# A change to a kernel

A Trainium2 kernel in raw Bass. Each change is traced through the code before it is run; then its result is given, and at the end why.

## The inputs

From the reference program:

~~~python
kernel_name = 'mk_sandwich_d4_jaxref_r8_8b810b'
~~~

The reference program's inputs, by name, type and shape:

~~~text
L0_attn_x: float32 [8, 256, 128]
L0_attn_W_in: float32 [128, 416]
L0_attn_conv_k: float32 [4, 1, 160]
L0_attn_theta: float32 [1, 1, 32, 4, 8]
L0_attn_decay_slopes: float32 [28]
L0_attn_anchor_slopes: float32 [4]
L0_attn_score_scale: float32 [32]
L0_attn_W_re: float32 [4, 4]
L0_attn_W_im: float32 [4, 4]
L0_attn_norm_scale: float32 [8]
L0_attn_W_out: float32 [128, 128]
L0_ffn_w1: float32 [8, 512, 128]
L0_ffn_w2: float32 [8, 128, 256]
L0_ffn_router_w: float32 [8, 128]
L1_attn_Wqkv: float32 [384, 128]
L1_attn_bqkv: float32 [384]
L1_attn_Wout: float32 [128, 128]
L1_attn_bout: float32 [128]
L1_ffn_Wr: float32 [8, 128]
L1_ffn_W1: float32 [8, 128, 512]
L1_ffn_b1: float32 [8, 512]
L1_ffn_W2: float32 [8, 512, 128]
L1_ffn_b2: float32 [8, 128]
L2_attn_W_attn: float32 [128, 384]
L2_attn_W_proj: float32 [128, 128]
L2_ffn_ln1_weight: float32 [128]
L2_ffn_ln1_bias: float32 [128]
L2_ffn_ln2_weight: float32 [128]
L2_ffn_ln2_bias: float32 [128]
L2_ffn_qkv_weight: float32 [192, 128]
L2_ffn_proj_weight: float32 [128, 128]
L2_ffn_router_weight: float32 [128, 8]
L2_ffn_moe_w1: float32 [8, 128, 256]
L2_ffn_moe_w2: float32 [8, 256, 128]
L3_attn_Wc_down: float32 [128, 64]
L3_attn_Wq_up: float32 [64, 128]
L3_attn_Wkv_up: float32 [64, 16]
L3_attn_Wc_proj: float32 [128, 128]
L3_ffn_w_gate: float32 [16, 128]
L3_ffn_w1_e: float32 [16, 64, 128]
L3_ffn_w3_e: float32 [16, 64, 128]
L3_ffn_w2_e: float32 [16, 128, 64]
L3_ffn_w1_s: float32 [128, 128]
L3_ffn_w3_s: float32 [128, 128]
L3_ffn_w2_s: float32 [128, 128]
~~~

## The kernel

This version passes the check below. Parts that the changes do not touch are left out, as marked.

~~~python
from contextlib import ExitStack
import numpy as np
import concourse.bass as bass
from concourse import mybir
ALU = mybir.AluOpType
ACT = mybir.ActivationFunctionType
AX = mybir.AxisListType
F32 = mybir.dt.float32
BF16 = mybir.dt.bfloat16
POOL_GROUPS = 3
P = 128
NB, L = 8, 256
T = L // P
D = 128
EPS = 1e-5
(L0_ATTN, L0_FFN, L1_ATTN, L1_FFN, L2_ATTN, L2_FFN, L3_ATTN, L3_FFN) = range(8)
# ... lines 17 to 24 left out
NH, HD = 16, 8
# ... lines 26 to 61 left out
PACKS_BF = {"cbf": Pack([("ident", P), ("mask_q", 384), ("mask_k", 384), ("before", P), ("ones", P)])}
def block_program(nc, x, packs, packs_bf, out):
    ctx = ExitStack()
    with ctx:
        def sb(name, shape, dt=F32):
            return ctx.enter_context(nc.sbuf_tensor(name, shape, dt))
        def sem(name):
            return ctx.enter_context(nc.semaphore(name))
        W = {n: sb("w_" + n, [P, pk.width]) for n, pk in PACKS.items()}
        W["cbf"] = sb("w_cbf", [P, PACKS_BF["cbf"].width], BF16)
        def w(pack, name):
            a, n = (PACKS.get(pack) or PACKS_BF[pack]).at[name]
            return W[pack][:, a:a + n]
        X = sb("X", [P, NB * T, D])
        H1 = sb("H1", [P, NB * T, D])
        h = sb("h", [P, T, D])
        hT = sb("hT", [P, L])
        hN = sb("hN", [P, L])
        hst, hmv, hve, hrs = (sb("hst", [P, T, 6]), sb("hmv", [P, T, 2]), sb("hve", [P, T]), sb("hrs", [P, T]))
        tst, tmv, tve, trs = (sb("tst", [P, T, 6]), sb("tmv", [P, T, 2]), sb("tve", [P, T]), sb("trs", [P, T]))
        tn = sb("tn", [P, T, D])
        mhalf = sb("mhalf", [P, T])
        eps = sb("eps", [P, T])
        warm_t = sb("warm_t", [P, 1])
        half_pi = sb("half_pi", [P, 1])
        one_c = sb("one_c", [P, 1])
        hundredth = sb("hundredth", [P, 1])
        wkc, wsc = sb("wkc", [P, TAPS, D]), sb("wsc", [P, TAPS, D])
        wab = sb("wab", [P, 2, P])
        wtmp = sb("wtmp", [P, 2, P])
        coef = sb("coef", [P, 2, P])
        wA, wB = sb("wA", [P, NM, D]), sb("wB", [P, NM, D])
        slope = sb("slope", [P, 4])
        logw = sb("logw", [P, L])
        theta = sb("theta", [P, NM])
        carry = sb("carry", [P, CHUNK_M, L])
        la, pw, den = sb("la", [P, L]), sb("pw", [P, L]), sb("den", [P, L])
        inv, arg, yT = sb("inv", [P, L]), sb("arg", [P, L]), sb("yT", [P, L])
        cb = sb("cb", [P, CHUNKS, CHUNK_M, L])
        sbuf = sb("sbuf", [P, CHUNKS, CHUNK_M, L])
        qf, kf, vf = (sb("qf", [P, T * NH, HD]), sb("kf", [P, T * NH, HD]), sb("vf", [P, T * NH, HD]))
# ... lines 103 to 109 stand in the diff
        PG8 = W["l0f"][:, 8 * 384:16 * 384].rearrange("p (h c) -> p h c", h=8)
        CB4 = cb[:].rearrange("p c m t -> p c (m t)")
        flat2 = sbuf[:].rearrange("p c m t -> p (c m t)")
        wide2 = W["l0f"][:, 8 * 2 * L:8 * 2 * L + L * NH // 2].bitcast(BF16).rearrange("p (s b q) -> p s b q", s=2, q=L)
        QTs, KTs = (QT[:], wide2[:, 0]), (KT[:], wide2[:, 1])
        QSs = (QS[:], flat2[:, 0:T * NH * SLOT // 2].bitcast(BF16).rearrange("p (n s) -> p n s", s=SLOT))
        VAs = (VA[:], flat2[:, T * NH * VW:2 * T * NH * VW].rearrange("p (t a w) -> p t a w", t=T, a=NH))
        vfs = (vf[:], PT[:, 0, 0:T * NH * HD].rearrange("p (n d) -> p n d", d=HD))
        def relu_slot(hh):
            return (PT if hh % 8 < 4 else CB4)[:, hh % 4, 0:384]
        rsum = sb("rsum", [P, T, NH])
        osb = sb("osb", [P, T, D])
        oT = sb("oT", [P, L])
        latT = sb("latT", [64, L])
        cbf_f = PT[:].rearrange("p a b -> p (a b)")
        cwx = PT[:].rearrange("p a b -> p (a b)").rearrange("p (t e f) -> p t e f", t=T, e=E16)
        sg, y = sb("sg", [P, 2, 2 * L]), sb("y", [P, 2, 2 * L])
        OT = sg[:].rearrange("p a b -> p (a b)")
        acc = sb("acc", [P, T, D])
        lg, ex = sb("lg", [P, T, E16]), sb("ex", [P, T, E16])
        gmx, gsm = sb("gmx", [P, T]), sb("gsm", [P, T])
        gtb, eqb = sb("gtb", [P, T, E16 * E16]), sb("eqb", [P, T, E16 * E16])
        rank = sb("rank", [P, T, E16])
        cw, cwn = sb("cw", [P, T, E16]), sb("cwn", [P, T, E16])
        hilo = sb("hilo", [P, 4, T * NG, 2])
        gsc, gal = sb("gsc", [P, T, NG]), sb("gal", [P, T, NG])
        msk = sb("msk", [P, T, E16])
        mbf, cum = sb("mbf", [P, T, E8], BF16), sb("cum", [P, E8], BF16)
        cum1 = sb("cum1", [P, E8], BF16)
        xst, xmv, xve, xrs = (sb("xst", [P, T, 6]), sb("xmv", [P, T, 2]), sb("xve", [P, T]), sb("xrs", [P, T]))
        nst, nmv, nve, nrs = (sb("nst", [P, T, 6]), sb("nmv", [P, T, 2]), sb("nve", [P, T]), sb("nrs", [P, T]))
        n1, n1T = sb("n1", [P, T, D]), sb("n1T", [P, L])
        q2 = sb("q2", [P, T, NG, 4, HD])
        KC, VC = sb("KC", [P, T, NG, NB, HD]), sb("VC", [P, T, NG, HD, NB])
        prod = PT[:].rearrange("p a b -> p (a b)").rearrange("p (a b) -> p a b", a=T * NG)
        sc2 = sb("sc2", [P, T * NH, NB])
        ex2 = sb("ex2", [P, T * NH, NB])
        mx2, sm2 = sb("mx2", [P, T * NH]), sb("sm2", [P, T * NH])
        ao, aoT = sb("ao", [P, T * NH, HD]), sb("aoT", [P, L])
        PS = ctx.enter_context(nc.psum_tensor("PS", [P, 8, 512], F32))
        PSB = PS[:].bitcast(BF16)
        Y = PS[:, 6, 0:L].rearrange("p (t d) -> p t d", t=T)
        TR = PS[:, 7, 0:L]
        GATES = {l: PS[:, b, o:o + T * E16].rearrange("p (t e) -> p t e", t=T)
                 for l, b, o in ((L0_FFN, 6, 0), (L1_FFN, 4, 0), (L2_FFN, 6, 0), (L3_FFN, 7, L))}
        HEAD_AT = {L0_FFN: 2, L1_FFN: 1, L3_FFN: 1}
        ROUTE_AT = {L0_FFN: 3, L1_FFN: 2, L3_FFN: 1}
        EXP_AT = {L0_FFN: 4, L1_FFN: 1, L3_FFN: 1}
        x_rest = sem("x_rest")
        x_in, w_in, wb_in, st_out = sem("x_in"), {n: sem("in_" + n) for n in PACKS}, sem("in_cbf"), sem("st_out")
        consts, cbf_ready, second_sets = sem("consts"), sem("cbf_ready"), sem("second_sets")
        hd_stat, hd_rstd, hd_h, hd_tr, hd_hT = (sem("hd_" + n) for n in ("stat", "rstd", "h", "tr", "hT"))
        tl_stat, tl_rstd = sem("tl_stat"), sem("tl_rstd")
        y_ready, x_done = sem("y_ready"), sem("x_done")
        a_w, a_soft, a_z, a_lg, a_p, a_u, a_red, a_trig, a_pp, a_ab, a_pr, a_sum, a_arg, a_yT = (
# ... lines 165 to 171 stand in the diff
        m_xst, m_xrs, m_st, m_rs, m_n1, m_tr, m_n1T, m_qkv, m_sc, m_ex, m_ao, m_aT, m_aTs, m_y = (
            sem("m_" + n) for n in "xst xrs st rs n1 tr n1T qkv sc ex ao aT aTs y".split())
        run = RUN
        order = {l: n for n, l in enumerate(run)}
        head0, k = {}, 0
        for n, l in enumerate(run):
            if n == 0 or run[n - 1] == L2_FFN:
                k += 1
            head0[l] = k - 1
            k += NB
        tail0, k = {}, 0
        for l in run:
            tail0[l] = k
            k += NB
        tails = k
        res0 = {l: NB * n for n, l in enumerate([a for a in run if a in (L0_ATTN, L1_ATTN, L2_ATTN, L3_ATTN)])}
        EARLY = 2
        AHEAD = 3
        FIRST_HALF = {L1_ATTN: 2, L3_ATTN: 2}
        COPIES = {L1_ATTN: 4, L3_ATTN: 3}
        LOADS = {L1_ATTN: 2, L3_ATTN: 1}
        KEY_HEADS = {L1_ATTN: NH, L3_ATTN: 1}
        def iterations(engine, one):
            one(-1, 1)
            one(0, 0)
            with engine.Fori(0, 2) as j:
                one(j * 2 + 1, 1)
                one(j * 2 + 2, 0)
            for i in range(5, NB + 1):
                one(i, i % 2)
        def within(i, u_off):
            return not isinstance(i, int) or 0 <= i + u_off < NB
        def split_keys(engine, l):
            nk = KEY_HEADS[l]
            kn = slice(0, T * NH, NH) if nk == 1 else slice(0, T * NH)
            cur, dst = kf[:, 0:T * nk], KS[:].rearrange("p n (s d) -> p n s d", d=HD)[:, kn]
            three = cur.unsqueeze(2).to_broadcast([P, T * nk, 3, HD])
            engine.tensor_copy(dst[:, :, 0:3, :], three)
            engine.drain()
            engine.tensor_tensor(cur, cur, dst[:, :, 0, :], ALU.subtract)
            engine.drain()
            engine.tensor_copy(dst[:, :, 3:6, :], three)
# ... lines 214 to 219 left out
            engine.sem_inc(AT[l]["ks"], 1)
        def split_queries(engine, l, par):
# ... lines 222 to 231 left out
            engine.sem_inc(AT[l]["qs"], 1)
# ... lines 233 to 247 left out
        def _(sp):
            xt = x.rearrange("b (t p) d -> p (b t) d", p=P)
            first = 2 * T
            sp.dma_start(X[:, 0:first, :], xt[:, 0:first, :]).then_inc(x_in, 16)
            for n in PACKS:
                sp.dma_start(W[n][:], packs[n]).then_inc(w_in[n], 16)
                if n == "l0a":
                    sp.dma_start(X[:, first:, :], xt[:, first:, :]).then_inc(x_rest, 16)
                    sp.dma_start(cbf_f[:, 0:PACKS_BF["cbf"].width], packs_bf["cbf"]).then_inc(wb_in, 16)
# ... lines 257 to 259 left out
            sp.dma_start(yt[:, 0:early_tiles, :], X[:, 0:early_tiles, :]).then_inc(st_out, 16)
            sp.wait_ge(x_done, 1 + tails)
            sp.dma_start(yt[:, early_tiles:, :], X[:, early_tiles:, :]).then_inc(st_out, 16)
            sp.wait_ge(st_out, 32)
        @block.gpsimd
        def _(pool):
            def rstd(stat, ready, count, mv, ve, rs):
                pool.wait_ge(stat, count)
                pool.tensor_tensor(ve[:], mv[:, :, 1], eps[:], ALU.add)
# ... lines 269 to 291 left out
            for l in run:
                if own_head(l):
                    head_rstd(head0[l] + 1)
                if l in (L1_ATTN, L3_ATTN):
                    a, nk = AT[l], KEY_HEADS[l]
                    if l == L1_ATTN:
# ... lines 298 to 304 left out
                    def values_for(u, par):
                        pool.wait_ge(a["ld"], (u + 1) * LOADS[l])
                        if not isinstance(u, int) or u >= 2:
                            pool.wait_ge(a["pv"], (u - 1) * QUADS)
                        pool.sem_inc(a["pl"], 1)
                        pool.tensor_copy(VAs[par][:, :, 0:nk, 0:HD],
                                         vfs[par][:, 0:T * nk].rearrange("p (t a) d -> p t a d", t=T)).then_inc(a["va"], 1)
                    def one(i, par):
                        if within(i, 1):
                            values_for(i + 1, 1 - par)
                        if within(i, 2):
                            pool.wait_ge(a["ld"], (i + 3) * LOADS[l])
                            pool.wait_ge(a["tr"], (i + 2) * COPIES[l])
                            pool.sem_inc(a["pl"], 1)
                            split_keys(pool, l)
                            head_rstd(i + (head0[l] + 4))
                            if not isinstance(i, int) or i >= 0:
                                pool.wait_ge(a["mtr"], 2 * i + 2)
                            pool.sem_inc(a["pl"], 1)
# ... lines 324 to 329 left out
                if l == L2_ATTN:
                    def squares(u):
                        for n, hh in enumerate(range(3, NH, 4)):
                            pool.wait_ge(AT[l]["pt"], u * NH + (hh + 1))
                            pg, pt = PG8[:, hh % 8], relu_slot(hh)
                            pool.tensor_tensor(pg, pt, hundredth[:].to_broadcast([P, 384]), ALU.add)
# ... lines 336 to 392 left out
        def _(act):
# ... lines 394 to 404 left out
            for l in run:
                if own_head(l):
                    head_copy(l, head0[l] + 1, plain=True)
                if l == L0_ATTN:
# ... lines 409 to 417 left out
                    act.sem_inc(a_sum, CHUNKS)
# ... lines 419 to 460 left out
                elif l in (L1_ATTN, L3_ATTN):
                    a = AT[l]
                    width, ntr, half = (2 * L if l == L1_ATTN else 384), COPIES[l], NH // 4
                    def latent(u):
                        act.wait_ge(a["lat"], u + 1)
                        act.activation(latT[:], PS[0:64, 7, 0:L], ACT.Copy).then_inc(a["lats"], 1)
                    def parts_copy(u, n, dst, bank=7):
                        act.wait_ge(a["tr"], u * ntr + (n + 1))
                        act.activation(dst, PSB[:, bank, 0:dst.shape[1] * L].rearrange("p (a b) -> p a b", b=L),
                                       ACT.Copy).then_inc(a["kq"], 1)
                    def maxima_copy(u, k, par):
                        act.wait_ge(a["mtr"], u * 2 + (k + 1))
                        act.activation(QTs[par][:, k * half:(k + 1) * half, :],
                                       PSB[:, 7, :].rearrange("p (a b) -> p a b", b=L), ACT.Copy).then_inc(a["mev"], 1)
# ... lines 475 to 486 left out
                    def one(i, par):
                        A, M, B, D = within(i, 0), within(i, 1), within(i, 2), within(i, -1)
                        lo, hi = slice(0, half), slice(half, 2 * half)
                        for k in range(NH):
                            if k == 0 and B and l == L3_ATTN:
# ... lines 492 to 500 left out
                            if k == 6 and B and l == L1_ATTN:
# ... lines 502 to 508 left out
                            if k == 13 and B:
                                parts_copy(i + 2, ntr - 2, KTs[par][:, 0:1] if l == L3_ATTN else KTs[par][:, hi])
# ... lines 511 to 515 left out
                    if l == L3_ATTN:
                        latent(0)
                    head_copy(l, head0[l] + 2)
                    if l == L1_ATTN:
# ... lines 520 to 602 left out
                else:
# ... lines 604 to 615 left out
                    with act.Fori(0, NB) as i:
                        for c in range(n_chunks):
                            cols = L if l == L3_FFN and c == 0 else 2 * L
                            gate = PS[:, 2 * (c % 2), 0:cols]
                            act.wait_ge(f["g"], i * n_chunks + (c + 1))
                            if l in (L0_FFN, L3_FFN):
                                act.activation(sg[:, c % 2, 0:cols], gate, func).then_inc(f["sg"], 1)
# ... lines 623 to 647 left out
        def _(pe):
            ident = w("const", "ident")
            identb = w("cbf", "ident")
# ... lines 651 to 656 left out
            pe.sem_inc(x_done, 1)
            for l in run:
# ... lines 659 to 673 left out
                if l == L0_ATTN:
                    pe.wait_ge(w_in["l0a"], 16)
                    pe.wait_ge(a_w, 1)
                    pe.sem_inc(a_pr, 2)
# ... lines 678 to 719 left out
                        unit(i, True)
                    unit(NB - 1, False)
                elif l in (L1_ATTN, L3_ATTN):
                    a = AT[l]
                    name = {L1_ATTN: "l1a", L3_ATTN: "l3a"}[l]
                    causal = l == L3_ATTN
                    ntr, half, rows = COPIES[l], NH // 4, PARTS + AUG
                    def project(u, t, bank=7):
                        ins = pe.matmul(PS[:, bank, 0:3 * D], hT[:, t * P:(t + 1) * P], w(name, "wqkv"),
                                        start=True, stop=True)
                        ins.then_inc(a["qkv"], 1)
                    def project_down(u):
                        pe.matmul(PS[0:64, 7, 0:L], w(name, "down"), hT[:], start=True, stop=True).then_inc(a["lat"], 1)
                    def project_up(u):
                        pe.wait_ge(a["lats"], u + 1)
                        for t in range(T):
                            n = D + 2 * HD
                            ins = pe.matmul(PS[:, 7, t * n:(t + 1) * n], latT[:, t * P:(t + 1) * P],
                                            w(name, "up")[0:64], start=True, stop=True)
                        ins.then_inc(a["qkv"], 1)
                    def parts_transpose(src, pairs, bank=7):
                        for b, pair in enumerate(pairs):
                            for t in range(T):
                                s = t * NH + 2 * pair
                                ins = pe.transpose(PSB[:, bank, b * L + t * P:b * L + (t + 1) * P],
                                                   src[:, s:s + 2, :].rearrange("p a b -> p (a b)"), identb)
                        return ins
                    def keys_transpose(u, pairs, bank=7):
                        pe.wait_ge(a["ks"], u + 1)
                        parts_transpose(KS[:], pairs, bank).then_inc(a["tr"], 1)
                    def queries_transpose(u, pairs, par, bank=7):
                        pe.wait_ge(a["qs"], u + 1)
                        parts_transpose(QSs[par], pairs, bank).then_inc(a["tr"], 1)
                    def maxima_transpose(u, k, par):
                        pe.wait_ge(a["m"], u * 2 + (k + 1))
                        parts_transpose(QSs[par], range(k * half, (k + 1) * half)).then_inc(a["mtr"], 1)
                    def score_mask(bank, mask):
                        pe.matmul(PS[:, bank, 0:384], identb, w("cbf", mask), start=True, stop=False,
                                  skip_group_check=True)
                    def max_block(hh, t, par):
                        b, r = 2 + hh % 2, 64 * (hh % 2)
# ... lines 761 to 767 stand in the diff
                        return pe.matmul(PS[:, b, t * L:(t + 1) * L - q0],
                                         KTs[par][r:r + rows, 0 if causal else hh // 2, t * P:(t + 1) * P],
                                         QTs[par][r:r + rows, hh // 2, q0:L],
                                         start=not causal, stop=True, skip_group_check=causal)
                    def step(i, k, par, for_maximum, u, hh, upar):
                        first = isinstance(i, int) and i == -1
                        if for_maximum:
                            if k == 0:
                                pe.wait_ge(a["kq"], (i + 1) * ntr + (ntr if first else FIRST_HALF[l]))
                            if k == NH // 2:
# ... lines 778 to 785 stand in the diff
                            if not isinstance(u, int) or u > 0 or hh >= 2:
                                pe.wait_ge(a["pt"], u * NH + (hh - 1))
                            if causal:
                                score_mask(hh % 2, "mask_k")
                        for t in range(T):
                            if for_maximum:
                                ins = max_block(k, t, 1 - par)
                                if t == T - 1:
                                    ins.then_inc(a["s"], 1)
                            if hh is not None:
                                ins = score_block(hh, t, upar)
                                if t == T - 1:
                                    ins.then_inc(a["st"], 1)
                    def values(u, g, par):
                        pe.wait_ge(a["pt"], u * NH + (g + 1) * HG)
                        if g == 0:
                            pe.wait_ge(a["va"], u + 1)
                            if not isinstance(u, int) or u > 0:
                                pe.wait_ge(a["o"], u)
                        at = (g % 2) * L
                        for kt in range(T):
                            q0 = P if causal and kt == 1 else 0
                            for j in range(HG):
                                hh = g * HG + j
                                ins = pe.matmul(PS[j * VW:(j + 1) * VW, 4 + g // 2, at + q0:at + L],
                                                VAs[par][:, kt, 0 if causal else hh, :],
                                                P8[:, hh % 8, kt * L:(kt + 1) * L - q0],
                                                start=kt == 0, stop=kt == 1,
                                                tile_position=(0, j * VW), skip_group_check=True)
                        ins.then_inc(a["pv"], 1)
                    def outputs_transpose(u):
                        pe.wait_ge(a["ot"], u + 1)
                        for n in range(T * NH // HG):
                            ins = pe.transpose(PS[:, 4 + n // 4, (n % 4) * P:(n % 4 + 1) * P],
                                               OT[:, n * P:(n + 1) * P], ident)
                        ins.then_inc(a["otr"], 1)
                    def outputs_back(u):
                        pe.wait_ge(a["o"], u + 1)
                        y_free(u)
                        for t in range(T):
                            ins = pe.transpose(PS[:, 6, L + t * P:L + (t + 1) * P], osb[:, t, :], ident)
                        ins.then_inc(a["oT"], 1)
# ... lines 828 to 832 left out
                    def one(i, par):
                        A, M, B, D = within(i, 0), within(i, 1), within(i, 2), within(i, -1)
                        for k in range(NH):
# ... lines 836 to 841 left out
                            if k == 0 and B:
                                pe.wait_ge(hd_hT, i + (head0[l] + 3))
                                pe.wait_ge(a["kq"], (i + 2) * ntr)
                                if l == L1_ATTN:
# ... lines 846 to 848 left out
                            if k == 1 and B:
                                if l == L1_ATTN:
                                    pe.wait_ge(a["ld"], (i + 2) * LOADS[l] + 1)
# ... lines 852 to 854 left out
                            if k == 2 and A:
                                if B:
                                    pe.wait_ge(a["ld"], (i + 3) * LOADS[l])
                                else:
                                    pe.wait_ge(a["kq"], NB * ntr)
                                    pe.wait_ge(a["mev"], 2 * i + 1)
# ... lines 861 to 869 left out
                            if k == 6 and B and l == L1_ATTN:
                                if A:
                                    pe.wait_ge(a["mev"], 2 * i + 2)
                                else:
                                    pe.wait_ge(a["ld"], (i + 3) * LOADS[l])
                                keys_transpose(i + 2, range(0, half))
                            if k == 8 and B:
                                if l == L1_ATTN:
                                    pe.wait_ge(a["kq"], (i + 2) * ntr + 1)
                                elif A:
                                    pe.wait_ge(a["mev"], 2 * i + 2)
                                else:
                                    pe.wait_ge(a["ld"], (i + 3) * LOADS[l])
                                queries_transpose(i + 2, range(0, half), par)
                            if k == 9 and B:
                                pe.wait_ge(a["kq"], (i + 2) * ntr + (ntr - 2))
# ... lines 886 to 888 left out
                            if k == 11 and M:
                                if B:
                                    pe.wait_ge(hd_hT, i + (head0[l] + 4))
                                else:
                                    pe.wait_ge(a["mev"], 2 * i + 2)
                                maxima_transpose(i + 1, 0, 1 - par)
                            if k == 13 and B:
                                pe.wait_ge(a["mev"], 2 * i + 3)
                                keys_transpose(i + 2, range(half, 2 * half) if l == L1_ATTN else range(1))
                            if k == 14 and A:
                                values(i, 3, par)
                            if k == 15 and B:
                                pe.wait_ge(a["kq"], (i + 2) * ntr + (ntr - 1))
# ... lines 902 to 905 left out
                    if l == L1_ATTN:
# ... lines 907 to 911 left out
                    pe.wait_ge(a["ld"], LOADS[l])
                    head_transpose(l, 0)
                    lo, hi = range(0, half), range(half, 2 * half)
                    if l == L1_ATTN:
# ... lines 916 to 923 left out
                elif l == L2_ATTN:
# ... lines 925 to 946 left out
                    def scores(u, hh):
# ... lines 948 to 950 left out
                        pe.matmul(PS[:, b, 0:384], identb, w("cbf", "mask_k"), start=True, stop=False,
                                  skip_group_check=True)
                        pe.matmul(PS[:, b, 0:L], KT[r:r + PARTS, hh // 2, 0:P], QT[r:r + PARTS, hh // 2, :],
                                  start=False, stop=True, skip_group_check=True)
                        pe.matmul(PS[:, b, L:384], KT[r:r + PARTS, hh // 2, P:L], QT[r:r + PARTS, hh // 2, P:L],
                                  start=False, stop=True, skip_group_check=True).then_inc(a["st"], 1)
                    def values(u, g):
# ... lines 958 to 960 left out
                        for n, s in enumerate((PG8, PN8)):
                            for kt in range(T):
                                q0 = P if kt == 1 else 0
                                for j in range(HG):
                                    hh = g * HG + j
                                    ins = pe.matmul(PS[j * VW:(j + 1) * VW, 4 + g // 2, at + q0:at + L],
                                                    VA[:, kt, hh, :], s[:, hh % 8, kt * L:(kt + 1) * L - q0],
                                                    start=n == 0 and kt == 0, stop=n == 1 and kt == 1,
                                                    tile_position=(0, j * VW), skip_group_check=True)
# ... lines 970 to 998 left out
                    pe.sem_inc(a["pv"], 2)
# ... lines 1000 to 1018 left out
                elif l == L2_FFN:
                    f, GATE = FF[l], GATES[l]
                    pe.wait_ge(w_in["l2f"], 16)
                    pe.sem_inc(f["y"], 2)
                    pe.sem_inc(f["o"], 2)
                    pe.sem_inc(f["oc"], 2)
# ... lines 1025 to 1053 left out
                    def earlier(u):
                        pe.wait_ge(f["rk"], u + 1)
                        for t in range(T):
                            pe.matmul(GATE[:, t, 8:16], w("cbf", "before"), mbf[:, t, :], start=True, stop=False)
                            ins = pe.matmul(GATE[:, t, 8:16], w("cbf", "ones"), (cum if t == 0 else cum1)[:],
# ... lines 1059 to 1106 left out
                else:
# ... lines 1108 to 1112 left out
                    pe.sem_inc(f["y"], 2)
                    pe.sem_inc(f["o"], 2)
                    pe.sem_inc(f["oc"], 2)
# ... lines 1116 to 1122 left out
                    with pe.Fori(0, NB) as i:
# ... lines 1124 to 1149 left out
                        def down(c):
# ... lines 1151 to 1160 left out
                            else:
# ... lines 1162 to 1167 left out
                                for b in range(nb):
                                    for t in range(T):
                                        w2 = (w(name, "w2s") if nb == 1 else
                                              w(name, "w2")[:, (2 * k + b) * D:(2 * k + b + 1) * D])
                                        ins = pe.matmul(Y[:, t, :], y[:, c % 2, b * L + t * P:b * L + (t + 1) * P], w2,
                                                        start=c == 0 and b == 0 and t == 0,
                                                        stop=c == n_chunks - 1 and b == nb - 1,
                                                        skip_group_check=True)
# ... lines 1176 to 1196 left out
        def _(dve):
# ... lines 1198 to 1218 left out
            def tail_add(l, i, src):
# ... lines 1220 to 1224 left out
                dve.tensor_tensor(X[:, bass.ds(i * T, T), :], X[:, bass.ds(i * T, T), :], tn[:], ALU.add)\
# ... lines 1226 to 1230 left out
            def gate_less_max(f, GATE, u):
                dve.wait_ge(f["gate"], u + 1)
                g8 = GATE[:, :, 0:E8]
                dve.tensor_reduce(gmx[:], g8, AX.X, ALU.max)
# ... lines 1235 to 1237 left out
            def gate_share(f, u, cw):
                e8 = ex[:, :, 0:E8]
                dve.wait_ge(f["gx"], u + 1)
                dve.tensor_reduce(gsm[:], e8, AX.X, ALU.add)
# ... lines 1242 to 1249 left out
            def top_compare(p, n, lower):
# ... lines 1251 to 1260 left out
                dve.tensor_tensor(gt, gt, eq, ALU.add)
                dve.drain()
            def top_rank(p, n, k, weighted, scratch_rank):
                gt = gtb[:, :, 0:n * n].rearrange("p t (j i) -> p t j i", i=n)
                dve.tensor_reduce(scratch_rank, gt, AX.X, ALU.add)
# ... lines 1266 to 1272 left out
            for l in run:
                if own_head(l):
                    head_stats(X, 0)
# ... lines 1276 to 1278 left out
                    for t in range(T):
                        ins = dve.tensor_scalar(h[:, t, :], X[:, t, :], hmv[:, t, 0:1], hrs[:, t:t + 1],
# ... lines 1281 to 1283 left out
                if order[l] == 0:
                    dve.wait_ge(x_rest, 16)
                    dve.wait_ge(wb_in, 16)
                    dve.tensor_copy(W["cbf"][:], cbf_f[:, 0:PACKS_BF["cbf"].width]).then_inc(cbf_ready, 1)
                if l == L0_ATTN:
# ... lines 1289 to 1301 left out
                    dve.tensor_tensor(wab[:, 1, :], wab[:, 1, :], wtmp[:, 1, :], ALU.add)
# ... lines 1303 to 1312 left out
                    dve.tensor_tensor(slope[:, 0:1], slope[:, 2:3], slope[:, 3:4], ALU.add)
# ... lines 1314 to 1316 left out
                    def exponents(u):
# ... lines 1318 to 1320 left out
                        dve.scalar_tensor_tensor(la[:], la[:], -20.0, logw[:], ALU.max, ALU.add).then_inc(a_lg, 1)
                    def reduce_turns(u, c):
                        dve.wait_ge(a_u, u * CHUNKS + (c + 1))
                        dve.tensor_scalar(sbuf[:, c], cb[:, c], MAGIC, None, ALU.add)
# ... lines 1325 to 1327 left out
                    def cumulate(u, c):
                        dve.wait_ge(a_pp, u * CHUNKS + (c + 1))
                        cf = carry[:].rearrange("p m t -> p (m t)")
                        for b in (cb, sbuf):
                            flat = b[:, c].rearrange("p m t -> p (m t)")
                            dve.tensor_tensor_scan(flat, cf, flat, 0.0, ALU.mult, ALU.add)
                        dve.drain()
                        dve.wait_ge(a_ab, u * CHUNKS + (c + 1))
                        for g, b in ((0, cb), (1, sbuf)):
                            flat = b[:, c].rearrange("p m t -> p (m t)")
                            ins = dve.tensor_tensor(flat, flat, PS[:, 1 + 2 * (c % 2) + g, :], ALU.mult)
                        ins.then_inc(a_pr, 1)
                    def unit(i, nxt, more):
                        head_stats(X, nxt)
                        reduce_turns(i, 2)
                        cumulate(i, 0)
                        reduce_turns(i, 3)
                        cumulate(i, 1)
                        head_norm(X, nxt, i + (head0[l] + 2))
                        dve.wait_ge(a_p, i + 1)
                        dve.tensor_tensor_scan(den[:], one_c[:].to_broadcast([P, L]), pw[:], 0.0, ALU.mult, ALU.add)
                        dve.drain()
                        dve.tensor_scalar(den[:], den[:], 1e-4, None, ALU.max)
                        dve.drain()
                        dve.reciprocal(inv[:], den[:])
                        cumulate(i, 2)
                        cumulate(i, 3)
                        if more:
                            exponents(i + 1)
                            reduce_turns(i + 1, 0)
                        dve.wait_ge(a_sum, i * CHUNKS + 2 * CHUNKS)
                        dve.tensor_tensor(arg[:], inv[:], PS[:, 5, 0:L], ALU.mult).then_inc(a_arg, 1)
                        if more:
                            reduce_turns(i + 1, 1)
                        dve.wait_ge(y_ready, i + (res0[l] + 1))
                        tail(l, i, Y)
                    exponents(0)
                    reduce_turns(0, 0)
                    reduce_turns(0, 1)
                    with dve.Fori(0, NB - 1) as i:
                        unit(i, i + 1, True)
                    unit(NB - 1, 0, False)
                elif l in (L1_ATTN, L3_ATTN):
# ... lines 1371 to 1377 stand in the diff
                            dve.wait_ge(a["qs"], u)
                            dve.wait_ge(a["ks"], u)
                        if not isinstance(u, int) or u > 1:
                            dve.wait_ge(a["va"], u - 1)
                    def load_qkv(u, t, par, bank=7):
                        dve.wait_ge(a["qkv"], u * LOADS[l] + (t + 1))
                        at = 0
                        for dst, width in ((qf[:], D), (kf[:], nk * HD), (vfs[par], nk * HD)):
                            flat = dst.rearrange("p n d -> p (n d)")
                            if l == L1_ATTN:
                                ins = dve.tensor_tensor(flat[:, t * width:(t + 1) * width], PS[:, bank, at:at + width],
                                                        w(name, "bqkv")[:, at:at + width], ALU.add)
                            else:
                                ins = dve.tensor_copy(
                                    flat[:, 0:T * width].rearrange("p (t f) -> p t f", t=T),
                                    PS[:, 7, 0:T * (D + 2 * HD)].rearrange("p (t f) -> p t f", t=T)[:, :, at:at + width])
                            at += width
                        ins.then_inc(a["ld"], 1)
                    def parts_copy(n, dst, bank):
                        dve.wait_ge(a["tr"], n + 1)
                        dve.tensor_copy(dst, PSB[:, bank, 0:dst.shape[1] * L].rearrange("p (a b) -> p a b", b=L))\
# ... lines 1399 to 1414 stand in the diff
                        dve.drain()
                        dve.tensor_tensor(m, m, QM[:, :, :, PARTS], ALU.subtract)
                        dve.drain()
                        dve.tensor_copy(QM[:, :, :, PARTS + 1], m)
                        dve.drain()
                        dve.tensor_tensor(QM[:, :, :, PARTS + 2], m, QM[:, :, :, PARTS + 1], ALU.subtract)
                        dve.drain().then_inc(a["m"], 1)
                    def normalise(u):
                        dve.wait_ge(a["otr"], u + 1)
                        O = PS[:, 4:6, :].rearrange("p b (g t j r) -> p t (b g) j r", g=2, t=T, j=HG)
                        ov = osb[:].rearrange("p t (g j d) -> p t g j d", g=NH // HG, j=HG)
                        rv = rsum[:].rearrange("p t (g j) -> p t g j", j=HG)
                        for t in range(T):
                            dve.reciprocal(rv[:, t], O[:, t, :, :, HD])
                        dve.drain()
                        for t in range(T):
                            ins = dve.tensor_tensor(ov[:, t], O[:, t, :, :, 0:HD],
                                                    rv[:, t].unsqueeze(3).to_broadcast([P, NH // HG, HG, HD]),
                                                    ALU.mult)
                        ins.then_inc(a["o"], 1)
                    def result_stats(u):
                        dve.wait_ge(y_ready, u + (res0[l] + 1))
                        if l == L1_ATTN:
                            dve.tensor_tensor(acc[:], Y, w(name, "bout").unsqueeze(1).to_broadcast([P, T, D]), ALU.add)
                            dve.drain()
                        tail_stats(result)
                    def one(i, par):
                        M, B, D_ = within(i, 1), within(i, 2), within(i, -1)
                        nxt = (i + 3) % NB
                        for k in range(NH):
                            if M:
                                maximum(i + 1, k)
                            if k < LOADS[l] and B:
                                if k == 0:
                                    load_ready(i + 2, par)
                                load_qkv(i + 2, k, par)
                            if k == 2 and D_:
                                normalise(i - 1)
                            if k == 3 and B:
                                head_stats(X, nxt)
                            if k == 5 and D_:
                                result_stats(i - 1)
                            if k == 6 and B:
                                head_norm(X, nxt, i + (head0[l] + 4))
# ... lines 1459 to 1466 left out
                    head_stats(X, 1)
                    load_qkv(0, 0, 0, 6)
                    if l == L1_ATTN:
# ... lines 1470 to 1473 left out
                    head_norm(X, 1, head0[l] + 2)
                    parts_copy(ntr - 2, KT[:, 0:1] if l == L3_ATTN else KT[:, half:], 3)
                    parts_copy(ntr - 1, QT[:, half:], 1)
                    iterations(dve, one)
                elif l == L2_ATTN:
# ... lines 1479 to 1519 left out
                    def linear(u, hh):
# ... lines 1521 to 1523 left out
                        if hh % 4 < 3:
                            pt = relu_slot(hh)
                            dve.wait_ge(a["pt"], u * NH + (hh + 1))
                            ins = dve.scalar_tensor_tensor(PG8[:, hh % 8], pt, 0.01, pt, ALU.add, ALU.mult)
                        ins.then_inc(a["m"], 1)
                    dve.wait_ge(w_in[name], 16)
                    head_stats(X, 1)
# ... lines 1531 to 1534 left out
                    head_norm(X, 1, head0[l] + 2)
# ... lines 1536 to 1538 left out
                    with dve.Fori(0, NB - 1) as i:
                        nxt = (i + 2) % NB
                        head_stats(X, nxt)
                        for hh in range(EARLY, NH):
# ... lines 1543 to 1547 left out
                            if hh == 10:
                                head_norm(X, nxt, i + (head0[l] + 3))
# ... lines 1550 to 1562 left out
                elif l == L2_FFN:
# ... lines 1564 to 1566 left out
                    def x_stats(u):
                        for t in range(T):
                            dve.bn_stats(xst[:, t, :], flat(X[:, bass.ds(u * T + t, 1), :]))
# ... lines 1570 to 1573 left out
                    def hidden_state(count, u):
                        dve.wait_ge(m_xrs, count)
                        for t in range(T):
                            dve.tensor_scalar(flat(H1[:, bass.ds(u * T + t, 1), :]), flat(X[:, bass.ds(u * T + t, 1), :]),
# ... lines 1578 to 1603 left out
                    def short_scores(u):
# ... lines 1605 to 1608 left out
                        dve.tensor_reduce(flat(sc2[:]), prod.rearrange("p a (b d) -> p (a b) d", d=HD), AX.X, ALU.add)
                        dve.drain()
                    def short_less_max(u):
                        dve.tensor_tensor(sc2[:], sc2[:], crow[:, bass.ds(u, 1), :].to_broadcast([P, T * NH, NB]),
                                          ALU.add)
                        dve.drain()
                        dve.tensor_reduce(mx2[:], sc2[:], AX.X, ALU.max)
# ... lines 1616 to 1618 left out
                    def short_values(u):
                        dve.wait_ge(m_ex, u + 1)
                        dve.tensor_reduce(sm2[:], ex2[:], AX.X, ALU.add)
# ... lines 1622 to 1626 left out
                        dve.tensor_reduce(flat(ao[:]), prod.rearrange("p a (b s) -> p (a b) s", s=NB), AX.X, ALU.add)
# ... lines 1628 to 1630 left out
                    def short_add(u):
                        dve.wait_ge(m_y, u + 1)
                        dve.tensor_tensor(H1[:, bass.ds(u * T, T), :], H1[:, bass.ds(u * T, T), :],
                                          PS[:, 3, 0:L].rearrange("p (t d) -> p t d", t=T), ALU.add)
                        dve.drain()
                    def choose(u):
                        gate_share(f, u, cw)
                        top(cw[:, :, 0:E8], E8, 2, cw[:, :, 0:E8], rank[:, :, 0:E8], w("const", "rank8"))
                        dve.tensor_reduce(gsm[:], cw[:, :, 0:E8], AX.X, ALU.add)
                        dve.tensor_scalar(mbf[:], rank[:, :, 0:E8], 2.0, None, ALU.is_lt)
                        dve.drain()
                        dve.tensor_tensor(cum1[:], cum[:], mbf[:, 0, :], ALU.add)
# ... lines 1643 to 1647 left out
                    def within_capacity(u):
# ... lines 1649 to 1651 left out
                        dve.tensor_tensor(cum[:], cum1[:], mbf[:, 1, :], ALU.add)
                        dve.drain()
                    def combine(u, c):
                        dve.wait_ge(f["o"], u * E8 + (c + 3))
                        for t in range(T):
# ... lines 1657 to 1659 left out
                            else:
                                ins = dve.scalar_tensor_tensor(acc[:, t, :], src, cw[:, t, c:c + 1], acc[:, t, :],
                                                               ALU.mult, ALU.add)
                        ins.then_inc(f["oc"], 1)
                        dve.drain()
                    def add_hidden(u):
                        dve.tensor_tensor(acc[:], acc[:], H1[:, bass.ds(u * T, T), :], ALU.add)
# ... lines 1667 to 1716 left out
                else:
                    f, GATE = FF[l], GATES[l]
                    n_chunks = {L0_FFN: 8, L1_FFN: 2, L3_FFN: 5}[l]
                    def group_scores(u):
                        dve.wait_ge(f["gx"], u + 1)
                        dve.tensor_scalar(ex[:], ex[:], 1.0, None, ALU.add)
# ... lines 1723 to 1735 left out
                        dve.tensor_tensor(gsc[:].rearrange("p t g -> p (t g)"), hilo[:, 2, :, 0],
                                          hilo[:, 3, :, 1], ALU.add)
                        dve.drain()
                    def group_choice():
# ... lines 1740 to 1742 left out
                        dve.tensor_scalar(gsc[:], gal[:], -1.0, None, ALU.add)
# ... lines 1744 to 1748 left out
                        dve.tensor_tensor(m4, m4, gb, ALU.add)
                        dve.drain()
                    def expert_shares():
                        top_rank(msk[:], E16, 4, msk[:], rank[:])
                        dve.tensor_reduce(gsm[:], msk[:], AX.X, ALU.add)
                        dve.drain()
                        dve.tensor_scalar(gsm[:], gsm[:], 1e-6, None, ALU.add)
# ... lines 1756 to 1773 left out
                    def combine(u, c):
                        dve.wait_ge(f["o"], u * n_chunks + (c + 3))
                        for t in range(T):
# ... lines 1777 to 1779 left out
                            else:
                                ins = dve.scalar_tensor_tensor(acc[:, t, :], src, cw[:, t, c:c + 1], acc[:, t, :],
                                                               ALU.mult, ALU.add)
                        ins.then_inc(f["oc"], 1)
                    def gated(u, c):
                        cols = L if l == L3_FFN and c == 0 else 2 * L
                        dve.wait_ge(f["sg"], u * n_chunks + (c + 1))
                        dve.wait_ge(f["o"], u * n_chunks + (2 if l == L3_FFN and c == 0 else c + 1))
                        ins = dve.tensor_tensor(y[:, c % 2, 0:cols], sg[:, c % 2, 0:cols],
                                                PS[:, 2 * (c % 2) + 1, 0:cols], ALU.mult)
# ... lines 1790 to 1803 left out
                    def unit(i, nxt, more):
                        def ahead():
                            if more:
                                head_stats(X, (i + 2) % NB)
                                if l != L1_FFN:
                                    gated(i + 1, 0)
                        if l == L0_FFN:
                            for c in range(1, n_chunks):
                                gated(i, c)
                                if c == 1:
                                    head_norm(X, nxt, i + (head0[l] + 2))
# ... lines 1815 to 1829 left out
                        elif l == L1_FFN:
                            head_norm(X, nxt, i + (head0[l] + 2))
                            dve.wait_ge(f["o"], i * n_chunks + (n_chunks + 2))
                            dve.tensor_tensor(acc[:], Y, w("l1f", "b2").unsqueeze(1).to_broadcast([P, T, D]), ALU.add)\
# ... lines 1834 to 1844 left out
                        else:
                            head_norm(X, nxt, i + (head0[l] + 2))
# ... lines 1847 to 1859 left out
                    head_stats(X, 1)
# ... lines 1861 to 1876 left out
def _constants():
# ... lines 1878 to 1885 left out
    mask_q = np.concatenate([later, np.zeros((P, P)), later], axis=1)
    mask_k = np.concatenate([np.where(r[:, None] > t[None, :], NEG, 0.0),
                             np.where(r[:, None] > r[None, :], NEG, 0.0)], axis=1)
    cbf = _pack(PACKS_BF["cbf"], dict(ident=np.eye(P), mask_q=mask_q, mask_k=mask_k,
                                      before=(r[:, None] < r[None, :]).astype(np.float32), ones=np.ones((P, P))))
    return const, cbf
def kernel(**inputs):
# ... lines 1893 to 1902 left out
    const, cbf = _constants()
    arrays = {
        "x": np.ascontiguousarray(v["L0_attn_x"]), "const": const, "cbf": cbf,
# ... lines 1906 to 1940 left out
    block_program(nc, aps["x"], {n: aps[n] for n in PACKS}, {"cbf": aps["cbf"]}, out)
    r = _run(nc, [{"in_" + n: a for n, a in arrays.items()}], core_ids=[0])
    return r.results[0]["result"]
~~~

## The check

Each version is built for the chip and then run in the instruction-level simulator with its race detector on. The run must end, and the outputs must be finite and agree with the reference within bounds. A version can fail by a data race, a semaphore race, a deadlock, NaN or inf, wrong values, a read of memory that it has not written, or a refusal by the build. The simulator fills memory that was never written with NaN and refuses most reads of bytes that still belong to an earlier tile.

## Change 1, to the kernel above

~~~diff
--- before.py
+++ after.py
@@ -103,7 +103,7 @@
         QS, KS = sb("QS", [P, T * NH, SLOT], BF16), sb("KS", [P, T * NH, SLOT], BF16)
         QT, KT = sb("QT", [P, NH // 2, L], BF16), sb("KT", [P, NH // 2, L], BF16)
         VA = sb("VA", [P, T, NH, VW])
-        mx = sb("mx", [P, NH, 3])
+        mx = sb("mx", [P, NH, T])
         PT = sb("PT", [P, 4, 2 * L])
         P8 = W["l0f"][:, 0:8 * 2 * L].rearrange("p (h c) -> p h c", h=8)
         PN8 = W["l0f"][:, 0:8 * 384].rearrange("p (h c) -> p h c", h=8)
@@ -165,7 +165,7 @@
             sem("a_" + n) for n in "w soft z lg p u red trig pp ab pr sum arg yT".split())
         AT = {l: {n: sem(f"t{l}_{n}") for n in (own + " qkv tr m st pt pv ot otr o oT oTs").split()}
               for l, own in ((L1_ATTN, "ld ks qs kq va pl s mx mtr mev"), (L2_ATTN, "split eva evd pn pg"),
-                             (L3_ATTN, "ld ks qs kq va pl s mx mtr mev lat lats"))}
+                             (L3_ATTN, "dl ld ks qs kq va pl s mx mtr mev lat lats"))}
         FF = {l: {n: sem(f"f{l}_{n}") for n in ("gate ge gx g y o oc " + own).split()}
               for l, own in ((L0_FFN, "hn sg"), (L1_FFN, "hn"), (L2_FFN, "c rk"), (L3_FFN, "hn sg cn c cT"))}
         m_ld, m_kp, m_vp = sem("m_ld"), sem("m_kp"), sem("m_vp")
@@ -761,7 +761,7 @@
                         o = slice(0, P) if causal and t == 0 else slice(P, 384) if causal else slice(t * L, (t + 1) * L)
                         return pe.matmul(PS[:, b, o], QTs[par][r:r + PARTS, hh // 2, t * P:(t + 1) * P],
                                          KTs[par][r:r + PARTS, 0 if causal else hh // 2, 0:o.stop - o.start],
-                                         start=not causal, stop=True, skip_group_check=causal)
+                                         start=True, stop=True)
                     def score_block(hh, t, par):
                         b, r = hh % 2, 64 * (hh % 2)
                         q0 = P if causal and t == 1 else 0
@@ -778,8 +778,6 @@
                                 pe.wait_ge(a["kq"], (i + 2) * ntr)
                             if not first or k >= 2:
                                 pe.wait_ge(a["mx"], (i + 1) * NH + (k - 1))
-                            if causal:
-                                score_mask(2 + k % 2, "mask_q")
                         if hh is not None:
                             if hh % (NH // 2) == 0:
                                 pe.wait_ge(a["mev"], u * 2 + (1 + hh // (NH // 2)))
@@ -1371,7 +1369,6 @@
                     a = AT[l]
                     name = {L1_ATTN: "l1a", L3_ATTN: "l3a"}[l]
                     ntr, nk, half = COPIES[l], KEY_HEADS[l], NH // 4
-                    nm = 2 if l == L1_ATTN else 3
                     result = acc if l == L1_ATTN else Y
                     def load_ready(u, par):
                         if not isinstance(u, int) or u > 0:
@@ -1399,16 +1396,19 @@
                            .then_inc(a["kq"], 1)
                     def maximum(u, hh):
                         dve.wait_ge(a["s"], u * NH + (hh + 1))
-                        keys = L if l == L1_ATTN else P
-                        dve.tensor_reduce(mx[:, hh, 0:nm],
-                                          PS[:, 2 + hh % 2, 0:nm * keys].rearrange("p (t k) -> p t k", t=nm),
-                                          AX.X, ALU.max).then_inc(a["mx"], 1)
+                        b = 2 + hh % 2
+                        if l == L1_ATTN:
+                            dve.tensor_reduce(mx[:, hh, 0:T], PS[:, b, 0:2 * L].rearrange("p (t k) -> p t k", t=T),
+                                              AX.X, ALU.max).then_inc(a["mx"], 1)
+                        else:
+                            dve.sem_inc(a["dl"], 1)
+                            for t, cols in ((0, slice(0, P)), (1, slice(P, 384))):
+                                ins = dve.tensor_tensor_reduce(PS[:, b, cols], PS[:, b, cols], w("cbf", "mask_q")[:, cols], 1.0,
+                                                               -3e38, ALU.add, ALU.max, mx[:, hh, t:t + 1])
+                            ins.then_inc(a["mx"], 1)
                     def maximum_parts(k, par):
                         hs = slice(k * NH // 2, (k + 1) * NH // 2)
                         dve.drain()
-                        if nm == 3:
-                            dve.tensor_tensor(mx[:, hs, 1], mx[:, hs, 1], mx[:, hs, 2], ALU.max)
-                            dve.drain()
                         m = mx[:, hs, 0:T].rearrange("p a t -> p t a")
                         QM = QSs[par].rearrange("p (t a) c -> p t a c", t=T)[:, :, hs]
                         dve.tensor_copy(QM[:, :, :, PARTS], m)
~~~

### Trace

1. The diff, hunk by hunk:
   - `mx` shrinks from `[P, NH, 3]` to `[P, NH, T]`, with T = 2.
   - L3_ATTN gains one semaphore, `dl`.
   - `max_block` on PE changes its flags to `start=True, stop=True` without the group-check skip (banks 2 and 3).
   - `step` loses `score_mask(2 + k % 2, "mask_q")`.
   - `nm` is deleted.
   - `maximum` on DVE keeps a `tensor_reduce` for L1_ATTN. For L3_ATTN it gets `sem_inc(dl)` and two `tensor_tensor_reduce` instructions that read and write PS bank `2 + hh % 2`, read `w("cbf", "mask_q")`, and write `mx[:, hh, t:t+1]`.
   - `maximum_parts` loses the merge of `mx[:, hs, 2]`.

2. Is any index of `mx` outside the smaller tile? L1 writes `mx[:, hh, 0:T]`, which is 0:2. L3 writes t = 0 and t = 1. The reader is `m = mx[:, hs, 0:T]`. The one printed reader of index 2 is deleted along with `nm`. Every printed index lies in 0..1, and the tile takes 64 fewer bytes per partition.

3. Semaphore `dl`: the names are built by `sem(f"t{l}_{n}")`, so `t6_dl` is new and unique. DVE increments it 16 times per unit, 128 in all, and no printed line waits on it. A wait satisfied by the wrong increment therefore cannot arise here. The total against the 256 semaphores on the core, of which some are reserved: the AT lists give 22 + 17 + 25, the FF lists 10 + 9 + 10 + 13, the `a_` list 14 and the `m_` lists 17. The packs and the head, tail and constant names add about 25. The sum is near 160, below the 256 on the core, of which some are reserved.

4. `max_block` for L3, head 0: t = 0 writes columns 0:128 of bank 2, with queries 0..127 stationary and keys 0..127 moving. t = 1 writes 128:384, with queries 128..255 and keys 0..255. Does the second `start=True` spoil the first? The Trainium skill's PSUM page says such a matmul clears the bits of the whole bank on its quadrants but leaves the data. Nothing accumulates onto 0:128 afterwards, so the clear has no later matmul to mislead. Each group opens and closes in one matmul, and the score block issued between them goes to bank 0 or 1. So bank 2 holds plain scores in all 384 columns when t = 1 completes and increments `s`. The removed mask matmul was the only former writer that came before these; it supplied values and carried no wait.

5. Is the mask still correct? `mask_q` is `[later, zeros, later]`. The first instruction adds columns 0:128 (`later`) to the t = 0 block and takes the maximum into `mx[:, hh, 0]`. The second adds columns 128:384 (`zeros, later`) to keys 0..127 and 128..255 of the second query tile, giving `mx[:, hh, 1]`. Before the change, indices 1 and 2 held the two halves and were merged by `ALU.max`; now one maximum covers both. The seed -3e38 is below any score, since every row has at least one unmasked key. The scale is 1.0. The mask values are the same bf16 ones that PE used to multiply by an identity. `NEG` itself is defined in lines left out, but it was already added to the same scores. The values agree.

6. Operand legality of `tensor_tensor_reduce`: in0 and out are fp32 in PSUM, in1 is bf16 in SBUF, and the accumulator output is fp32 `[P, 1]` in SBUF. The PSUM page allows VectorE one tensor input from PSUM and 4-byte writes; there is one PSUM input, and the output is fp32. Mixed input types already occur on DVE: `dve.tensor_tensor(m, m, QM[:, :, :, PARTS], ALU.subtract)` takes an fp32 `m` and a bf16 `QM`. Shapes are 128 and 256 columns on both sides. Output and input are the same elements at the same positions, and a PSUM operand rules out the two-port mode, so the in-place write is elementwise safe. The argument order of the builder is not printed; numbers, then two operators, then the output fits a scale, seed, op0, op1, accumulator form.

7. Who writes the mask before DVE reads it? `dve.tensor_copy(W["cbf"][:], ...)` runs on DVE under `order[l] == 0`, after `wait_ge(wb_in, 16)`. Three whole layers with many `dve.drain()` calls follow before L3_ATTN. No printed line rewrites `W["cbf"]`. The read is ordered.

8. DVE now writes banks 2 and 3. Can PE touch the bank meanwhile? PE waits `a["mx"] >= (i + 1) * NH + (k - 1)` before head k of unit i + 1.
   - First trip, i = -1: k = 0 and k = 1 have no wait and use fresh banks 2 and 3. At k = 2 it waits for 1, meaning head 0 is reduced, and reuses bank 2.
   - Middle, i = 3, k = 0: unit 4 waits for 63, so unit 3's head 14 (bank 2) is done. k = 1 waits for 64, covering head 15 in bank 3.
   - Last, i = 6, k = 15: it waits for 126, so head 13 of unit 7 (bank 3) is done.

   The increment sits on the second `tensor_tensor_reduce` only. The PSUM page gives ScalarE/VectorE queues as strict FIFO, and the first instruction uses the same bank and a different column range. Its write precedes the counted completion in that queue, as with the several `tensor_tensor` instructions of `load_qkv` under one increment. In the other direction, `dve.wait_ge(a["s"], u * NH + (hh + 1))` holds DVE until both matmuls finish, because MATMULs complete in program order.

9. Is the wait lost by the inserted `dve.sem_inc(a["dl"], 1)`? The order on the queue is wait, sem_inc, then the two reduces; the wait blocks the sequencer before either reduce is dispatched. `pool.sem_inc(a["pl"], 1)` has the same position after waits on Pool.

10. Same-engine hazards on `mx`: the reader `maximum_parts` begins with `dve.drain()`, so accumulator outputs of the earlier heads have landed before `tensor_copy(QM..., m)`. The remaining steps drain between each write and read of `m`. The next unit's writes to `mx` come after `dve.drain().then_inc(a["m"], 1)`. With the merge gone, the first `drain` directly precedes the first reader.

11. Is there a new cycle? PE needs `mx`, DVE needs `s`; counts per head stay one increment each: 16 per unit for both. No wait was added on either side, so the wait graph is unchanged.

12. The riskiest new access is DVE's in-place write of PSUM banks 2 and 3. It is closed by the wait on `s` before it and the increment of `mx` after the second instruction, which PE waits for before reusing the bank. Residual doubt rests on the builder's form of `tensor_tensor_reduce`. The forecast is that the version passes.

Verdict before the run: it passes the check (chance of passing: 77 in 100).

### Result

The version passed the check. It also gave the right result on a Trainium2 chip.

## Why change 1 passed

A near version failed with a data race:

~~~text
RaceCondition: Single-core race (core 0)
WRITE(masked) without proper synchronization with prior op WRITE(masked) which is DVE instruction #2538, but this WRITE is only synchronized with DVE instructions through #2537.
Prior Instruction I-8659 : DVE TENSOR_TENSOR_REDUCE_ADD_MAX out=[dt.float32@masked_set:[[384, 128], [1, 128]], dt.float32@mx_set:[[32, 128], [1, 1]]] in=[dt.float32@PS_set+1024:[[4096, 128], [1, 128]], dt.bfloat16@w_cbf_set+128:[[1152, 128], [1, 128]], -300000000000000000000000000000000000000, 1] isa_opcode=174 verify=True op_name=TENSOR_TENSOR_REDUCE_ADD_MAX rd1_en=True subdim=0 shape=CustomDveShape.TTSS imm2=0.0 row=1 perf_max=0 stateful=False 
[cut]
~~~

From that version to this one:

~~~diff
--- before.py
+++ after.py
@@ -105,5 +105,4 @@
         VA = sb("VA", [P, T, NH, VW])
         mx = sb("mx", [P, NH, T])
-        masked = sb("masked", [P, 384])
         PT = sb("PT", [P, 4, 2 * L])
         P8 = W["l0f"][:, 0:8 * 2 * L].rearrange("p (h c) -> p h c", h=8)
@@ -1405,5 +1404,5 @@
                             dve.sem_inc(a["dl"], 1)
                             for t, cols in ((0, slice(0, P)), (1, slice(P, 384))):
-                                ins = dve.tensor_tensor_reduce(masked[:, cols], PS[:, b, cols], w("cbf", "mask_q")[:, cols], 1.0,
+                                ins = dve.tensor_tensor_reduce(PS[:, b, cols], PS[:, b, cols], w("cbf", "mask_q")[:, cols], 1.0,
                                                                -3e38, ALU.add, ALU.max, mx[:, hh, t:t + 1])
                             ins.then_inc(a["mx"], 1)
~~~

The delicate place is the full-size output that each `tensor_tensor_reduce` must write besides its maximum. In the near version every head writes the same SBUF tile `masked`. The message's prior instruction writes `masked` columns 0:128 from bank 2 (`PS_set+1024`), and its maximum into the first element of `mx`: head 0, t = 0. The later write is not named; likely it is head 1's t = 0. Its `dve.wait_ge(a["s"], u * NH + (hh + 1))` waits for 2. PE reaches that without waiting for head 0's maximum, because `if not first or k >= 2` skips the `mx` wait at k = 1. For later heads too, PE's `mx` wait orders the write only after the maximum two heads back.

This version writes in place to `PS[:, b, cols]`, `b = 2 + hh % 2`, so a location recurs only two heads later. Head 2 needs `s` = 3, PE's matmuls for it need `mx` >= 1, and head 0's second reduce gives that. This DVE to PE to DVE chain orders the reuse; t = 0 and t = 1 are disjoint columns. The code supplies the chain. The rule that DVE queue order alone does not order the two writes comes from the message. Whether the near version goes wrong on a chip: not run.

The trace in hindsight. The forecast was right; step 8 decided it, with its waits 1, 63, 64 and 126 correct.
Step 3 is false: "22 + 17 + 25" is 21 + 16 + 24, and "10 + 9 + 10 + 13" is 9 + 8 + 9 + 12; the sum is still under the 256 on the core, of which some are reserved.
Step 8 is false in "have no wait and use fresh banks 2 and 3": k = 0 waits for `kq` 3, and the prologue's `parts_copy(ntr - 2, ..., 3)` has read bank 3; that wait orders it.
Step 7 rested on the unprinted `RUN`, step 10 on unprinted calls of `maximum_parts`, step 6 on a guessed argument order.
The result settles that the builder takes the operands and that the checker accepts one increment on the second reduce.

To carry over. When a fused reduce on VectorE gains a full-size output, check that each reuse of that output is ordered by an explicit drain or a semaphore chain covering the earlier write: a bank alternating under PE's two-heads-back wait had such a chain here, a single scratch tile rewritten every head had neither.
